# A change to a kernel

A Trainium2 kernel in raw Bass. Each change is traced through the code before it is run; then its result is given, and at the end why.

## The inputs

From the reference program:

~~~python
kernel_name = 'mk_macaron_d1_jaxref_r4_d4a4eb'
~~~

The reference program's inputs, by name, type and shape:

~~~text
L0_attn_x: float32 [2, 2048, 256]
L0_attn_norm_w: float32 [256]
L0_attn_W_in: float32 [1024, 256]
L0_attn_conv_w: float32 [512, 1, 4]
L0_attn_conv_b: float32 [512]
L0_attn_W_dt: float32 [512, 512]
L0_attn_b_dt: float32 [512]
L0_attn_W_B: float32 [16, 512]
L0_attn_W_C: float32 [16, 512]
L0_attn_A_log: float32 [512, 16]
L0_attn_D_param: float32 [512]
L0_attn_W_out: float32 [256, 512]
L0_attn_residual_scale: float32 []
L0_ffn_w1: float32 [1024, 256]
L0_ffn_b1: float32 [1024]
L0_ffn_w2: float32 [256, 1024]
L0_ffn_b2: float32 [256]
~~~

## The kernel

This version passes the check below. Parts that the changes do not touch are left out, as marked.

~~~python
import math
from collections import namedtuple
from contextlib import ExitStack
import concourse.bass as bass
from concourse import mybir
F32 = mybir.dt.float32
F32R = mybir.dt.float32r
ALU = mybir.AluOpType
ACT = mybir.ActivationFunctionType
AX = mybir.AxisListType
P = 128
B, L, D = 2, 2048, 256
E = 512
N = 16
H = 1024
TAPS = 4
KD, KE, KH = D // P, E // P, H // P
TT = 256
TILES = L // TT
G = B * TT // P
COLS = B * TT
S = 10
W = S + 1
ROWS = KE * B * N
CB = 12
CT = CB * S
BLOCKS = -(-L // S)
CHUNKS = -(-BLOCKS // CB)
LP = ((CHUNKS + 1) * CB + 1) * S + 8
HALF = CT // 2
DT_MID, DT_HALF = (0.1 + 0.001) / 2, (0.1 - 0.001) / 2
A_HALF = 5.0
DTA_HALF = 8.0
SHARP = 0.5
CLAMP = 20.0
FIRST = 80 * 1024
# ... lines 37 to 43 stand in the diff
    LAST = TILES - 1
    psT, psR, psD = banks[:, 0:2], banks[:, 2:6], banks[:, 6:8]
    psN = psT.rearrange("p k (h d) -> p (k h) d", d=D)
    g = first.put("g", [P, 2, KH, COLS], F32R)
    xT = first.put("xT", [P, 2, KD, COLS], F32R)
    gf = first.put("gf", [P, GF, COLS])
    xt = first.put("xt", [P, XT, G, D])
    xn = first.put("xn", [P, G, D])
    yT = first.put("yT", [P, KD, COLS])
    x1 = first.put("x1", [P, G, D])
    r = first.put("r", [P, G, D])
    zn = first.put("zn", [P, G, D])
    xbuf = second.put("xbuf", [P, KE, B, TAPS - 1 + TT])
    cv = second.put("cv", [P, KE, COLS])
    win = second.put("win", [P, KD, 2 * E])
    zT = second.put("zT", [P, KD, COLS])
# ... lines 60 to 68 stand in the diff
    wbc = own.put("wbc", [P, KE, 2 * N])
    convw = own.put("convw", [P, KE, TAPS])
    convb = own.put("convb", [P, KE])
    bdt = own.put("bdt", [P, KE])
    normw = own.put("normw", [P, KD])
    dtbias = own.put("dtbias", [P, 1])
    ones = own.put("ones", [P, 1])
    vz, rz, s1, s2 = (own.put(f"ln2_{n}", [P, G]) for n in ("vz", "rz", "s1", "s2"))
    ln1 = Rows(own, sem, "ln1")
    ln2 = Rows(own, sem, "ln2")
    raw1 = sg[:].rearrange("p a c -> p (a c)").rearrange("p (k h) -> p k h", k=KD)
    raw2 = e[:].rearrange("p a (c d) -> p (a c) d", d=D)
    w1n = u[:].rearrange("p a (c d) -> p (a c) d", d=D)
    w2n = dt[:].rearrange("p a c -> p (a c)").rearrange("p (k h) -> p k h", k=KD)
    pad = cv
    raw1_in, raw2_in, w1n_in, w2n_in, b_in, p_in, padded = (
        sem(n) for n in ("raw1_in", "raw2_in", "w1n_in", "w2n_in", "b_in", "p_in", "padded"))
    filled, consts, set_up, pad_zero, halo_done = (
        sem(n) for n in ("filled", "consts", "set_up", "pad_zero", "halo_done"))
    signs, sums, means = (sem(n) for n in ("signs", "sums", "means"))
    xn_ready, t1_done, hi_ready, lo_ready = (sem(n) for n in ("xn_ready", "t1_done", "hi_ready", "lo_ready"))
    ring_done, ring_read = sem("ring_done"), sem("ring_read")
    split_hi, split_lo = sem("split_hi"), sem("split_lo")
    dn_done, yT_ready, t2_done, x1_ready = (sem(n) for n in ("dn_done", "yT_ready", "t2_done", "x1_ready"))
    ln2_steps, rz_ready, r_ready, zn_ready = (sem(n) for n in ("ln2_steps", "rz_ready", "r_ready", "zn_ready"))
    vz_ready = sem("vz_ready")
    t3_done, zT_ready, conv_steps, xc_ready = (sem(n) for n in ("t3_done", "zT_ready", "conv_steps", "xc_ready"))
    abs_done, exp_done, l_ready, sp_ready, th_ready = (
        sem(n) for n in ("abs_done", "exp_done", "l_ready", "sp_ready", "th_ready"))
    dt_ready, u_ready = sem("dt_ready"), sem("u_ready")
    r_out, sg_out, bc_out, dt_out, u_out = (sem(n) for n in ("r_out", "sg_out", "bc_out", "dt_out", "u_out"))
    x_in = [sem(f"x_in{q}") for q in range(XT)]
    xc_out = [sem(f"xc_out{q}") for q in range(2)]
    order = [("up", i, m) for i in range(2) for m in range(KH)]
    for i in range(TILES):
        if i >= 1:
            order.append(("bc", i - 1, 0))
        order += [("x", i, m) for m in range(KE)]
        if 1 <= i < LAST:
            order += [("up", i + 1, m) for m in range(KH)]
        order += [("gate", i, m) for m in range(KE)]
        order += [("dt", i, m) for m in range(KE)]
    order.append(("bc", TILES - 1, 0))
    use = {what: n for n, what in enumerate(order)}
    CONV = KE * TAPS
    def steps(i):
        return bass.ds(i * TT, TT)
    def store(sp, name, tile, done, i):
        sp.dma_start(dram[name][:, :, steps(i)],
                     tile.rearrange("p a (b t) -> p (a b) t", b=B)).then_inc(done, 16)
    def store_dt_u(sp, i):
        sp.wait_ge(dt_ready, i + 1)
        store(sp, "dt", dt[:], dt_out, i)
        sp.wait_ge(u_ready, i + 1)
        store(sp, "u", u[:], u_out, i)
    def exp_v(act, i):
        act.wait_ge(abs_done, i + 1)
        act.activation(e[:], e[:], ACT.Exp, scale=-1.0).then_inc(exp_done, 1)
    def log_v(act, i):
        act.wait_ge(exp_done, i + 1)
        act.activation(e[:], e[:], ACT.Ln, bias=ones[:]).then_inc(l_ready, 1)
# ... lines 130 to 146 left out
    def sync(sp, scan, post):
# ... lines 148 to 183 left out
        sp.dma_start(dram["bc"][:, :, L:LP], zero[0:2 * N, 0:B, :]).then_inc(padded, 16)
        store_r(0)
        for i in range(TILES):
# ... lines 187 to 190 left out
            sp.wait_ge(xc_ready, 2 * (i + 1))
# ... lines 192 to 198 left out
            if i == 3:
                post.load_params(sp)
                sp.wait_ge(padded, 48)
                scan.load_first(sp)
# ... lines 203 to 240 left out
    def tensor(pe):
# ... lines 242 to 262 left out
        def down(i):
            if i >= 1:
                pe.wait_ge(yT_ready, KD * i)
# ... lines 266 to 273 left out
        def turn_y(i):
            pe.wait_ge(yT_ready, KD * (i + 1))
# ... lines 276 to 281 left out
        def turn_zn(i):
            pe.wait_ge(zn_ready, G * (i + 1))
            pe.wait_ge(x1_ready, i + 1)
            for k in range(KD):
                for q in range(G):
                    mm = pe.transpose(psT[:, k, q * P:(q + 1) * P], zn[:, q, k * P:(k + 1) * P], w.ident[:])
                mm.then_inc(t3_done, 1)
# ... lines 289 to 302 left out
        def project_bc(i):
            out = fill(("bc", i, 0))
            for k in range(KE):
                mm = pe.matmul(out[0:2 * N, :], wbc[:, k, :], xc[:, i % 2, k, :],
# ... lines 307 to 318 left out
        for i in range(TILES):
# ... lines 320 to 322 left out
            pe.wait_ge(zT_ready, KD * (i + 1))
# ... lines 324 to 331 left out
            pe.wait_ge(xc_ready, 2 * (i + 1))
# ... lines 333 to 337 left out
    def scalar(act, scan, post):
# ... lines 339 to 353 left out
        def scale_y(i, d):
# ... lines 355 to 357 left out
            act.activation(yT[:, d, :], psD[:, d, :], ACT.Identity, bias=w.b2[:, d:d + 1],
                           scale=w.a2[:, d:d + 1]).then_inc(yT_ready, 1)
        def copy_z(i):
            for k in range(KD):
                act.wait_ge(t3_done, KD * i + k + 1)
                act.activation(zT[:, k, :], psT[:, k, :], ACT.Copy,
                               scale=normw[:, k:k + 1]).then_inc(zT_ready, 1)
# ... lines 365 to 370 left out
        def silu_xc(i):
            for c in range(2):
                act.wait_ge(conv_steps, CONV * i + (c + 1) * KE * TAPS // 2)
# ... lines 374 to 376 left out
                act.activation(xc[:, i % 2, 2 * c:2 * c + 2, :], cv[:, 2 * c:2 * c + 2, :],
                               ACT.Silu).then_inc(xc_ready, 1)
# ... lines 379 to 390 left out
        def copy_bc(i):
# ... lines 392 to 396 left out
            act.activation(bcs[:], src[0:2 * N, :], ACT.Copy).then_inc(ring_read, 1)
# ... lines 398 to 422 left out
        for i in range(TILES):
            copy_z(i)
            if i == LAST:
                scan.tanhs(act, 0, 11, 14)
# ... lines 427 to 432 left out
            else:
                copy_x(i, 0, 1)
                scan.tanhs(act, 0, 14, 16)
                copy_x(i, 1, 2)
                scan.tanhs(act, 0, 16, 18)
                copy_x(i, 2, 3)
                scan.tanhs(act, 0, 18, 20)
                copy_x(i, 3, KE)
                scan.tanhs(act, 0, 20, 33)
# ... lines 442 to 455 left out
            if i == LAST:
                scan.tanhs(act, 0, 33, 36)
            if i >= 1:
                tanh_v(act, i - 1)
            if i == 4:
                scan.decay_rates(act)
# ... lines 462 to 464 left out
            if i == LAST - 1:
# ... lines 466 to 468 left out
                scan.tanhs(act, 0, 0, 3)
                add_bias(i, 2, 3)
                scan.tanhs(act, 0, 3, 7)
                add_bias(i, 3, KE)
                scan.tanhs(act, 0, 7, 11)
        scan.tanhs(act, 0, 36, 50)
# ... lines 475 to 477 left out
        scan.tanhs(act, 0, 50, KE * N)
        tanh_v(act, LAST)
    def vector(dve, scan, post):
# ... lines 481 to 518 left out
        def apply2(i):
            dve.wait_ge(rz_ready, i + 1)
            if i >= 1:
                dve.wait_ge(t3_done, KD * i)
# ... lines 523 to 525 left out
        def convolve(i):
            if i >= 1:
                dve.wait_ge(xc_ready, 2 * i)
            n = CONV * i
            for c0 in range(0, KE, 2):
                for tap in range(TAPS):
                    for c in (c0, c0 + 1):
                        if tap == 0:
                            dve.wait_ge(ring_read, use["x", i, c] + 1)
                        else:
                            dve.wait_ge(conv_steps, n - 1)
                        out = cv[:, c, :].rearrange("p (b t) -> p b t", b=B)
                        src = xbuf[:, c, :, tap:tap + TT]
                        if tap == 0:
                            dve.tensor_scalar(out, src, convw[:, c, 0:1], convb[:, c:c + 1],
                                              ALU.mult, ALU.add).then_inc(conv_steps, 1)
                        else:
                            dve.scalar_tensor_tensor(out=out, in0=src, scalar=convw[:, c, tap:tap + 1],
                                                     in1=out, op0=ALU.mult, op1=ALU.add
                                                     ).then_inc(conv_steps, 1)
                        n += 1
            dve.wait_ge(conv_steps, n)
# ... lines 548 to 551 left out
            dve.wait_ge(sums, 1 if means_of is w.a1 else 2)
            dve.tensor_scalar(means_of[:], means_of[:], size, None, ALU.mult).then_inc(means, 1)
        def abs_v(i):
            dve.wait_ge(ring_read, use["dt", i, KE - 1] + 1)
            dve.wait_ge(dt_ready, i)
            dve.scalar_tensor_tensor(out=e[:], in0=v[:], scalar=-1.0, in1=v[:], op0=ALU.mult,
                                     op1=ALU.max).then_inc(abs_done, 1)
        def add_bias(i):
            dve.wait_ge(ring_read, use["dt", i, 0])
            dve.wait_ge(th_ready, i)
            for m in range(KE):
                dve.wait_ge(ring_done, use["dt", i, m] + 1)
                dve.tensor_scalar(v[:, m, :], psR[:, use["dt", i, m] % RING, :], bdt[:, m:m + 1], None,
                                  ALU.add).then_inc(ring_read, 1)
        dve.memset(pad[:], 0.0).then_inc(pad_zero, 1)
        dve.memset(xbuf[:, :, :, 0:TAPS - 1], 0.0).then_inc(halo_done, 1)
        dve.memset(dtbias[:], -DT_MID * SHARP / (DT_HALF + 1e-8)).then_inc(set_up, 1)
        dve.memset(ones[:], 1.0).then_inc(set_up, 1)
        stats1(0)
        apply1(0)
        dve.wait_ge(w1n_in, 32)
        mean_abs(w1n, w.a1, 1.0 / D)
        low_x(0)
        stats1(1)
        apply1(1)
        split_g(0, 0, KH)
        dve.wait_ge(w2n_in, 16)
        mean_abs(w2n, w.a2, 0.5 / H)
        dve.wait_ge(b_in, 32)
        dve.tensor_scalar(w.b2[:], w.b2[:], 0.5, None, ALU.mult).then_inc(means, 1)
        low_x(1)
        residual(0)
        split_g(1, 0, KH // 2)
        apply2(0)
        split_g(1, KH // 2, KH)
        dve.wait_ge(p_in, 16 * 7)
        dve.wait_ge(padded, 48)
        for i in range(TILES):
            if i + 2 < TILES:
                stats1(i + 2)
                apply1(i + 2)
            if i == LAST:
                abs_v(i - 1)
            convolve(i)
            if 1 <= i < LAST:
                split_g(i + 1, 0, KH)
            if i + 2 < TILES:
                low_x(i + 2)
            if i >= 1:
                softplus(dve, i - 1)
            if i < LAST:
                residual(i + 1)
            if i >= 1:
                dt_u(dve, i - 1)
            if i < LAST:
                apply2(i + 1)
            if i == 4:
                scan.decay_scale(dve)
                post.residual_steps(dve)
        add_bias(LAST)
# ... lines 612 to 621 stand in the diff
RING = 4
DB = 16
GR = NCH // DB
FB = NB - (NB // DB) * DB
DCHUNKS = 1 + NB // DB
AHEAD = 4
DRING = 6
Scan = namedtuple("Scan", """sync gpsimd tensor scalar vector load_first tanhs decay_rates decay_scale
    decay_ready y_out y_copied y_summed inp_ready""")
def chunk_of(j):
    return (0, j) if j < FB else (1 + (j - FB) // DB, (j - FB) % DB)
def blocks_of(c):
    return FB if c == 0 else DB
def first_of(c):
    return 0 if c == 0 else FB + (c - 1) * DB
def scan_stage(nc, dram, w, areas, banks, sem, pre):
    own, first, second = areas
    dtc = own.put("dtc", [P, 2, KE * B, DB * S])
    uc = [own.put(f"uc{k}", [P, KE * B, HALF]) for k in range(2)]
    bc = [own.put(f"bc{q}", [P, 2, B, N, S]) for q in range(RING)]
    a16 = own.put("a16", [P, NCH])
    ones = own.put("sc_ones", [P, P])
    sq = own.put("sc_sq", [P, B, NCH])
    ss = own.put("sc_ss", [P, B])
    nq = own.put("nq", [P, B])
    qs = own.put("qs", [P, B])
    rc = own.put("rc", [P, B])
    u0 = own.put("u0", [P, KE * B, 2])
    b0 = own.put("b0", [P, B, N, 2])
# ... lines 651 to 659 stand in the diff
    a_in, s_in, blk_out, consts = sem("a_in"), sem("s_in"), sem("blk_out"), sem("s_consts")
    dt_in = [sem(f"dt_in{q}") for q in range(2)]
    u_in = [sem(f"u_in{q}") for q in range(2)]
    bc_in = [sem(f"bc_in{q}") for q in range(RING)]
    zeroed, a_steps, tanh_done, decay_ready = (sem(n) for n in ("s_zeroed", "a_steps", "tanh_done", "decay_ready"))
    u_moved, inp_ready, carry_ready, h_ready = (sem(n) for n in ("u_moved", "inp_ready", "carry_ready", "h_ready"))
    sq_ready, sum_ready, q_copied, q_held = (sem(n) for n in ("sq_ready", "sum_ready", "q_copied", "q_held"))
    norm_ready, hc_ready, y_summed, y_copied = (sem(n) for n in ("norm_ready", "hc_ready", "y_summed", "y_copied"))
    y_out = [sem(f"y_out{q}") for q in range(2)]
    def inp(m):
        return psI[m % B][:, 0:NCH * W].rearrange("p (r e) -> p r e", e=W)
    def state(m):
        return h[:, (m // B) % 2, m % B]
    def tanh_rows(c, r):
        k, i = r // GR, r % GR
        held = tb[:, 0:blocks_of(c), k] if c % 2 == 0 else tb[:, k, 0:blocks_of(c)]
        return held[:, :, :, i, :]
    def tanh_block(j, b):
        c, k = chunk_of(j)
        return tb[:, k, :, b] if c % 2 == 0 else tb[:, :, k, b]
    def tile_of(t):
        return min(t // TT, TILES - 1)
    def relayout(sp, c):
        sp.wait_ge(pre.bc_out, 16 * (tile_of((c + 1) * CT) + 1))
        for q in range(2):
            for b in range(B):
                sp.dma_start(
                    dram["blk"][c * CB:(c + 1) * CB, q, b, :, :].rearrange("k n t -> n k t"),
                    dram["bc"][q * N:(q + 1) * N, b, c * CT + 1 - q:c * CT + 1 - q + CT]
                    .rearrange("n (k t) -> n k t", t=S)).then_inc(blk_out, 16)
    def load_dt(sp, c):
        t0, n = first_of(c) * S + 1, blocks_of(c) * S
        sp.wait_ge(pre.dt_out, 16 * (tile_of(t0 + n - 1) + 1))
        sp.dma_start(dtc[:, c % 2, :, 0:n], dram["dt"][:, :, t0:t0 + n]).then_inc(dt_in[c % 2], 16)
    def load_u(sp, g):
        sp.wait_ge(pre.u_out, 16 * (tile_of((g + 1) * HALF) + 1))
        sp.dma_start(uc[g % 2][:], dram["u"][:, :, g * HALF + 1:g * HALF + 1 + HALF]
                     ).then_inc(u_in[g % 2], 16)
    def load_bc(sp, j):
        sp.dma_start(bc[j % RING][:], dram["blk"][j:j + 1].rearrange("o q b n t -> o (q b n t)")
                     .broadcast_to([P, 2 * B * N * S])).then_inc(bc_in[j % RING], 16)
    def load_first(sp):
        sp.dma_start(a16[:], dram["alog"]).then_inc(a_in, 16)
        load_dt(sp, 0)
        relayout(sp, 0)
        load_u(sp, 0)
        load_u(sp, 1)
        load_dt(sp, 1)
        sp.dma_start(u0[:], dram["u"][:, :, 0:2]).then_inc(s_in, 16)
        for b in range(B):
            sp.dma_start(b0[:, b], dram["bc"][0:N, b:b + 1, 0:2].rearrange("n b t -> b n t")
                         .broadcast_to([P, N, 2])).then_inc(s_in, 16)
        sp.wait_ge(blk_out, 64)
        for j in range(RING - 1):
# ... lines 714 to 723 stand in the diff
            if dk == 1 and dc + 2 < DCHUNKS:
                sp.wait_ge(tanh_done, (dc + 1) * NCH)
                load_dt(sp, dc + 2)
            if j == 4:
                pre.store_dt_u(sp, TILES - 1)
            if k == 1 and c + 2 < CHUNKS:
                relayout(sp, c + 2)
            if k % HB == 1 and j // HB + 2 < HALVES:
                sp.wait_ge(u_moved, j // HB + 1)
                load_u(sp, j // HB + 2)
            if j + RING - 1 < NB:
                if (j + RING - 1) % CB == 0:
                    sp.wait_ge(blk_out, ((j + RING - 1) // CB + 1) * 64)
# ... lines 737 to 751 stand in the diff
            b = m % B
            pool.wait_ge(q_copied, m + 1)
            pool.tensor_scalar(qs[:, b:b + 1], nq[:, b:b + 1], 3.0e38, 1.0, ALU.min,
                               ALU.max).then_inc(q_held, 1)
            if m >= B:
                pool.wait_ge(carry_ready, m - B + 1)
            pool.wait_ge(q_held, m + 1)
# ... lines 759 to 770 stand in the diff
                ALU.mult).then_inc(hc_ready, 1)
        for m in range(B):
            norm(m)
        pool.wait_ge(pre.ring_read, len(pre.order))
        pool.wait_ge(pre.sg_out, 16 * TILES)
        pool.wait_ge(pre.xc_out[0], 16 * TILES // 2)
        pool.wait_ge(pre.u_ready, TILES - 1)
        for m in range(UNITS):
            if m + B < UNITS:
                norm(m + B)
            weigh(m)
    def tensor(pe, post):
        def total(m):
            b = m % B
            pe.wait_ge(sq_ready, m + 1)
            if m >= 1:
                pe.wait_ge(q_copied, m)
            pe.matmul(psQ[:, b:b + 1], ones[:], ss[:, b:b + 1], start=True, stop=True).then_inc(sum_ready, 1)
        def move_u(g):
            pe.wait_ge(u_in[g % 2], 16 * (g // 2 + 1))
            if g >= 2:
                pe.wait_ge(inp_ready, (g - 1) * HB * B)
            pe.matmul(psU[:, g % 2, 0:KE * B * HALF], w.ident[:], uc[g % 2][:].rearrange("p a t -> p (a t)"),
# ... lines 794 to 803 stand in the diff
                               start=(n == 0), stop=(n == N - 1))
            if n1 == N:
                mm.then_inc(y_summed, 1)
        pe.wait_ge(consts, 1)
        pe.wait_ge(pre.ring_read, len(pre.order))
        move_u(0)
        for m in range(B):
            total(m)
        for m in range(UNITS):
            if m + B < UNITS:
# ... lines 814 to 824 stand in the diff
            readout(p, n0, N)
    def decay_rates(act):
        act.wait_ge(a_in, 16)
        act.activation(a16[:], a16[:], ACT.Tanh, scale=SHARP / (A_HALF + 1e-8)).then_inc(a_steps, 1)
        act.wait_ge(a_steps, 1)
        act.activation(a16[:], a16[:], ACT.Exp, scale=A_HALF / SHARP).then_inc(a_steps, 1)
    def decay_scale(dve):
        dve.wait_ge(a_steps, 2)
        dve.tensor_scalar(a16[:], a16[:], -SHARP / (DTA_HALF + 1e-8), None, ALU.mult).then_inc(a_steps, 1)
    def tanhs(act, c, lo, hi):
        if lo == 0:
            act.wait_ge(dt_in[c % 2], 16 * (c // 2 + 1))
            if c == 0:
                act.wait_ge(a_steps, 3)
        for r in range(lo, hi):
            if c >= 1 and r // GR < blocks_of(c - 1):
                act.wait_ge(decay_ready, (first_of(c - 1) + r // GR + 1) * B)
            k = r // N
            act.activation(
                tanh_rows(c, r),
                dtc[:, c % 2, k * B:(k + 1) * B, 0:blocks_of(c) * S].rearrange("p b (k e) -> p k b e", e=S),
                ACT.Tanh, scale=a16[:, r:r + 1]).then_inc(tanh_done, 1)
    def scalar(act, pre):
        def squares(m):
            b = m % B
            act.wait_ge(h_ready, m + 1)
            if m >= B:
                act.wait_ge(sum_ready, m - B + 1)
            act.activation(sq[:, b, :], state(m - B)[:, :, S], ACT.Square,
                           accum_out=ss[:, b:b + 1]).then_inc(sq_ready, 1)
        def copy_q(m):
            b = m % B
            act.wait_ge(sum_ready, m + 1)
            if m >= B:
                act.wait_ge(q_held, m - B + 1)
            act.activation(nq[:, b:b + 1], psQ[:, b:b + 1], ACT.Copy).then_inc(q_copied, 1)
        def decays(m):
            j, b = m // B, m % B
            c, k = chunk_of(j)
            if k == 0 and b == 0:
                act.wait_ge(tanh_done, (c + 1) * NCH)
            if m >= DRING:
                act.wait_ge(h_ready, m - DRING + B + 1)
            act.activation(
                decay[:, m % DRING].rearrange("p (g i e) -> p g i e", g=DB, e=W)[:, :, :, 1:],
                tanh_block(j, b), ACT.Exp, scale=DTA_HALF / SHARP).then_inc(decay_ready, 1)
        def carry(m):
            b = m % B
            act.wait_ge(norm_ready, m + 1)
            act.wait_ge(inp_ready, m + 1)
# ... lines 875 to 883 stand in the diff
                           psY[:, 0:KE * B * wide].rearrange("p (c t) -> p c t", t=wide),
                           ACT.Copy).then_inc(y_copied, 1)
        def rows_at(m):
            c, k = chunk_of((m + AHEAD - B) // B)
            if c + 1 >= DCHUNKS:
                return c + 1, []
            half = [k * GR + i for i in range(GR)][m % B * 2:m % B * 2 + 2]
            if k == blocks_of(c) - 1:
                half = [k * GR + i for i in range(GR)] if m % B == 0 else []
            if m == 0:
                half = list(range(GR)) + half
            spare = FB * GR + m - 1
            if c == 0 and FB * GR <= spare < NCH:
                half.append(spare)
            return c + 1, half
        for m in range(B):
            squares(m)
        for m in range(AHEAD):
            decays(m)
            if m < B:
                copy_q(m)
        for m in range(B):
            carry(m)
        for m in range(UNITS):
            c, rows = rows_at(m)
            if m == 1:
# ... lines 910 to 917 stand in the diff
                copy_q(m + B)
            for r in rows[1:]:
                tanhs(act, c, r, r + 1)
            if m + AHEAD < UNITS:
# ... lines 922 to 928 stand in the diff
            j, b = m // B, m % B
            g, o = j // HB, j % HB * S
            if j % HB == 0 and b == 0:
                dve.wait_ge(u_moved, g + 1)
            if b == 0:
                dve.wait_ge(bc_in[j % RING], 16 * (j // RING + 1))
            if m >= B:
                dve.wait_ge(h_ready, m + 1)
            dve.tensor_tensor(
                inp(m)[:, :, 1:].rearrange("p (c n) e -> p c n e", c=KE),
                psU[:, g % 2, 0:KE * B * HALF].rearrange("p (c b t) -> p b c t", b=B, t=HALF)
                [:, b, :, o:o + S].unsqueeze(2).broadcast_to([P, KE, N, S]),
                bc[j % RING][:, 0, b].unsqueeze(1).broadcast_to([P, KE, N, S]),
                ALU.mult).then_inc(inp_ready, 1)
        def scan(m):
            dve.wait_ge(carry_ready, m + 1)
            dve.wait_ge(decay_ready, m + 1)
            if m >= 2 * B:
                dve.wait_ge(hc_ready, m - 2 * B + 1)
            dve.tensor_tensor_scan(state(m).rearrange("p r e -> p (r e)"), decay[:, m % DRING],
                                   psI[m % B][:, 0:NCH * W], 0.0, ALU.mult, ALU.add).then_inc(h_ready, 1)
        dve.wait_ge(pre.xc_ready, 2 * TILES)
        dve.wait_ge(pre.zT_ready, KD * TILES)
        dve.wait_ge(pre.yT_ready, KD * TILES)
        dve.wait_ge(pre.ring_done, pre.turn_of["gate", TILES - 1, KE - 1] + 1)
        dve.memset(decay[:].rearrange("p q (r e) -> p (q r) e", e=W)[:, :, 0], 0.0).then_inc(zeroed, 1)
        dve.wait_ge(s_in, 48)
        for b in range(B):
            dve.tensor_tensor(
                state(b - B)[:, :, S].rearrange("p (c n) -> p c n", c=KE),
                u0[:, :, 0].rearrange("p (c b) -> p b c", b=B)[:, b].unsqueeze(2).broadcast_to([P, KE, N]),
                b0[:, b, :, 0].unsqueeze(1).broadcast_to([P, KE, N]),
                ALU.mult).then_inc(h_ready, 1)
        dve.wait_ge(zeroed, 1)
        pre.softplus(dve, TILES - 1)
        for m in range(B):
            inputs(m)
        pre.dt_u(dve, TILES - 1)
        for m in range(UNITS):
            scan(m)
            if m + B < UNITS:
                inputs(m + B)
            k = UNITS - m
            if k in (18, 16, 14, 12):
                post.skip(dve, 0, (18 - k) // 2)
            if k in (10, 8, 6, 4):
                post.gate(dve, 0, (10 - k) // 2)
    return Scan(sync, gpsimd, tensor, scalar, vector, load_first, tanhs, decay_rates, decay_scale,
                decay_ready, y_out, y_copied, y_summed, inp_ready)
Post = namedtuple("Post", """sync gpsimd tensor scalar vector load_params fetch project residual_scale residual_steps
    skip gate""")
def post_stage(nc, dram, out, w, areas, banks, sem, pre, scan):
    own, first, second = areas
    GF = 4
    psT, psX, psM, psD = banks[:, 0:2], banks[:, 2:4].rearrange("p k (h d) -> p (k h) d", d=D), banks[:, 4:6], banks[:, 6:8]
    dpar = own.put("dpar", [P, KE])
    rscale = own.put("rscale", [P, 1])
    ln = Rows(own, sem, "q_ln")
    ys, xc, sg, r = [], [], [], []
    for q in range(2):
# ... lines 989 to 997 left out
    g = second.put("q_g", [P, 2, KH, COLS], F32R)
    gf = second.put("q_gf", [P, GF, COLS])
    yT = second.put("q_yT", [P, KD, COLS])
    res = second.put("q_res", [P, 2, G, D])
# ... lines 1002 to 1006 left out
    dn_done, yT_ready, t2_done, res_ready = (sem(f"q_{n}") for n in ("dn_done", "yT_ready", "t2_done", "res_ready"))
# ... lines 1008 to 1013 left out
    def fetch(sp, i, what):
# ... lines 1015 to 1017 left out
        if what == "y":
            if i >= 2:
                sp.wait_ge(proj_done, i - 1)
            chunk = min((i + 1) * TT - 1, L - 1) // CT
            for q in range(2):
                sp.wait_ge(scan.y_out[q], 16 * (chunk // 2 + (q <= chunk % 2)))
            load("y", ys, y_in)
        if what == "xc":
            sp.wait_ge(pre.xc_out[i % 2], 16 * (i // 2 + 1))
            load("xc", xc, xc_in)
        if what == "sg":
            sp.wait_ge(pre.sg_out, 16 * (i + 1))
            load("sg", sg, sg_in)
        if what == "r":
# ... lines 1032 to 1035 left out
            sp.wait_ge(pre.r_out, 32 * (i + 1))
# ... lines 1037 to 1046 left out
        for i in range(TILES):
            if i + 2 < TILES:
                for what in ("y", "xc", "sg", "r"):
                    fetch(sp, i + 2, what)
            store(i)
        for q in range(2):
            sp.wait_ge(stored[q], 32 * (TILES // 2))
    def gpsimd(pool):
        def rstd(i):
            pool.wait_ge(ln.var_ready, i + 1)
            if i >= 1:
                pool.wait_ge(xn_ready, G * i)
            pool.tensor_tensor(ln.rs[:], ln.ve[:], w.mhalf[:], ALU.pow).then_inc(ln.rstd_ready, 1)
        for i in range(TILES):
            rstd(i)
    def project(pe, i):
        pe.wait_ge(gated, KE * (i + 1))
        if i == 0:
            pe.wait_ge(w_in, 16)
        if i >= 2:
            pe.wait_ge(res_ready, i - 1)
        for q in range(G):
            for k in range(KE):
                mm = pe.matmul(psX[:, q, :], ys[i % 2][:, k, q * P:(q + 1) * P], wout[:, k, :],
                               start=(k == 0), stop=(k == KE - 1))
        mm.then_inc(proj_done, 1)
    def tensor(pe):
        def turn_xn(i):
            pe.wait_ge(xn_ready, G * (i + 1))
            for k in range(KD):
                for q in range(G):
                    mm = pe.transpose(psT[:, k, q * P:(q + 1) * P], xn[:, q, k * P:(k + 1) * P], w.ident[:])
                mm.then_inc(t1_done, 1)
        def up(i):
            pe.wait_ge(hi_ready, KD * (i + 1))
            pe.wait_ge(lo_ready, KD * (i + 1))
            for m in range(KH):
                if i * KH + m >= 2:
                    pe.wait_ge(gelu_done, i * KH + m - 1)
                for k in range(KD):
                    for half in range(2):
                        mm = pe.matmul(psM[:, m % 2, :], w.s1[:, k, m * P:(m + 1) * P], xT[:, half, k, :],
                                       start=(k == 0 and half == 0), stop=(k == KD - 1 and half == 1))
                mm.then_inc(up_done, 1)
        def down(i):
            pe.wait_ge(split_lo, KH * (i + 1))
            if i >= 1:
                pe.wait_ge(yT_ready, KD * i)
            for d in range(KD):
                for k in range(KH):
                    for half in range(2):
                        mm = pe.matmul(psD[:, d, :], w.s2[:, k, d * P:(d + 1) * P], g[:, half, k, :],
                                       start=(k == 0 and half == 0), stop=(k == KH - 1 and half == 1))
                mm.then_inc(dn_done, 1)
        def turn_y(i):
            pe.wait_ge(yT_ready, KD * (i + 1))
            if i + 1 < TILES:
                pe.wait_ge(x2_ready, i + 2)
            for q in range(G):
                for d in range(KD):
# ... lines 1107 to 1113 stand in the diff
                project(pe, i + 1)
            down(i)
            if i + 1 < TILES:
                turn_xn(i + 1)
            turn_y(i)
    def residual_scale(act):
        act.wait_ge(par_in, 32)
        act.activation(rscale[:], rscale[:], ACT.Exp, scale=-1.0).then_inc(scale_steps, 1)
    def scalar(act):
        def high_x(i):
            for k in range(KD):
                act.wait_ge(t1_done, KD * i + k + 1)
                act.activation(xT[:, 0, k, :], psT[:, k, :], ACT.Copy).then_inc(hi_ready, 1)
        def gelus(i):
            for m in range(KH):
                act.wait_ge(up_done, i * KH + m + 1)
                if i * KH + m >= GF:
                    act.wait_ge(split_lo, i * KH + m - GF + 1)
                act.activation(gf[:, m % GF, :], psM[:, m % 2, :], ACT.Gelu, bias=w.b1[:, m:m + 1],
                               scale=w.a1[:, m:m + 1]).then_inc(gelu_done, 1)
        def scale_y(i):
            if i >= 1:
                act.wait_ge(t2_done, i)
            for d in range(KD):
                act.wait_ge(dn_done, KD * i + d + 1)
# ... lines 1139 to 1144 stand in the diff
            if i + 1 < TILES:
                high_x(i + 1)
    def residual_steps(dve):
        dve.wait_ge(scale_steps, 1)
        dve.tensor_scalar(rscale[:], rscale[:], 1.0, None, ALU.add).then_inc(scale_steps, 1)
        dve.wait_ge(scale_steps, 2)
        dve.reciprocal(rscale[:], rscale[:]).then_inc(scale_steps, 1)
        dve.wait_ge(scale_steps, 3)
        dve.tensor_scalar(rscale[:], rscale[:], 0.5, None, ALU.mult).then_inc(scale_steps, 1)
    def skip(dve, i, k):
        if k == 0:
            dve.wait_ge(y_in[i % 2], 16 * (i // 2 + 1))
            dve.wait_ge(xc_in[i % 2], 16 * (i // 2 + 1))
        dve.scalar_tensor_tensor(out=ys[i % 2][:, k, :], in0=xc[i % 2][:, k, :],
                                 scalar=dpar[:, k:k + 1], in1=ys[i % 2][:, k, :], op0=ALU.mult,
                                 op1=ALU.add).then_inc(skipped, 1)
    def gate(dve, i, k):
        dve.wait_ge(skipped, KE * i + k + 1)
        if k == 0:
            dve.wait_ge(sg_in[i % 2], 16 * (i // 2 + 1))
        dve.tensor_tensor(ys[i % 2][:, k, :], ys[i % 2][:, k, :], sg[i % 2][:, k, :], ALU.mult).then_inc(gated, 1)
    def vector(dve):
        def residual(i):
            dve.wait_ge(proj_done, i + 1)
            dve.wait_ge(r_in[i % 2], 32 * (i // 2 + 1))
            if i >= 2:
                dve.wait_ge(res_ready, i - 1)
            dve.scalar_tensor_tensor(out=x2[:, i % 2], in0=psX[:], scalar=rscale[:], in1=r[i % 2][:],
                                     op0=ALU.mult, op1=ALU.add).then_inc(x2_ready, 1)
            dve.wait_ge(x2_ready, i + 1)
            if i >= 1:
                dve.wait_ge(xn_ready, G * i)
            ln.on_dve(dve, x2[:, i % 2], i, 1e-5)
        def apply(i):
            dve.wait_ge(ln.rstd_ready, i + 1)
            if i >= 1:
                dve.wait_ge(t1_done, KD * i)
            for k in range(G):
                dve.tensor_scalar(xn[:, k, :], x2[:, i % 2, k, :], ln.mv[:, k, 0:1], ln.rs[:, k:k + 1],
                                  ALU.subtract, ALU.mult).then_inc(xn_ready, 1)
        def low_x(i):
            for k in range(KD):
                dve.wait_ge(hi_ready, KD * i + k + 1)
                dve.tensor_tensor(xT[:, 1, k, :], psT[:, k, :], xT[:, 0, k, :].bitcast(F32),
                                  ALU.subtract).then_inc(lo_ready, 1)
        def split_g(i):
            if i >= 1:
                dve.wait_ge(dn_done, KD * i)
            for m in range(KH):
                dve.wait_ge(gelu_done, i * KH + m + 1)
                dve.tensor_copy(g[:, 0, m, :], gf[:, m % GF, :]).then_inc(split_hi, 1)
                dve.wait_ge(split_hi, KH * i + m + 1)
                dve.tensor_tensor(g[:, 1, m, :], gf[:, m % GF, :], g[:, 0, m, :].bitcast(F32),
                                  ALU.subtract).then_inc(split_lo, 1)
        def finish(i):
            dve.wait_ge(t2_done, i + 1)
            if i >= 2:
                dve.wait_ge(stored[i % 2], 32 * (i // 2))
            dve.tensor_tensor(res[:, i % 2], psX[:], x2[:, i % 2], ALU.add).then_inc(res_ready, 1)
        def product(i):
# ... lines 1205 to 1222 left out
class Area:
    def __init__(self, nc, offset, size):
        self.nc, self.offset, self.end = nc, offset, offset + size
    def put(self, name, shape, dtype=F32):
        place = self.part(-(-4 * math.prod(shape[1:]) // 32) * 32)
        return self.nc.alloc_sbuf_tensor_at(name, shape, dtype, offset=place)
    def part(self, size):
        place, self.offset = self.offset, self.offset + size
        assert self.offset <= self.end
        return place
# ... lines 1233 to 1256 left out
def build(nc, dram, out):
    def scratch(name, shape):
        return nc.dram_tensor(f"scratch_{name}", shape, F32, kind="Internal").ap()
    dram = dict(dram)
# ... lines 1261 to 1265 left out
    dram["bc"] = scratch("bc", (2 * N, B, LP))
    dram["blk"] = scratch("blk", (CHUNKS * CB, 2, B, N, S))
    dram["r"] = scratch("r", (B, L, D))
    with ExitStack() as ctx:
# ... lines 1270 to 1273 left out
        first, second = own.part(FIRST), own.part(SECOND)
        def areas():
            return own, Area(nc, first, FIRST), Area(nc, second, SECOND)
        banks = ctx.enter_context(nc.psum_tensor("banks", [P, 8, COLS], F32))
        w = FfnWeights(own)
        pre = pre_stage(nc, dram, w, areas(), banks, sem)
        scan = scan_stage(nc, dram, w, areas(), banks, sem, pre)
        post = post_stage(nc, dram, out, w, areas(), banks, sem, pre, scan)
        nc.all_engine_barrier()
        with nc.Block() as block:
            @block.sync
            def _(sp):
                pre.sync(sp, scan, post)
                scan.sync(sp, pre, post)
                post.sync(sp)
            @block.gpsimd
            def _(pool):
                pre.gpsimd(pool)
                scan.gpsimd(pool)
                post.gpsimd(pool)
            @block.tensor
            def _(pe):
                pre.tensor(pe)
                scan.tensor(pe, post)
                post.tensor(pe)
            @block.scalar
            def _(act):
                pre.scalar(act, scan, post)
                scan.scalar(act, pre)
                post.scalar(act)
            @block.vector
            def _(dve):
                pre.vector(dve, scan, post)
                scan.vector(dve, pre, post)
                post.vector(dve)
def kernel(L0_attn_x, L0_attn_norm_w, L0_attn_W_in, L0_attn_conv_w, L0_attn_conv_b, L0_attn_W_dt, L0_attn_b_dt,
# ... lines 1310 to 1330 left out
    arrays, dram = {}, {}
    for name, x in ins.items():
        x = np.ascontiguousarray(x)
        arrays[f"in_{name}"] = x
        dram[name] = nc.dram_tensor(f"in_{name}", x.shape, mybir.dt.from_np(x.dtype), kind="ExternalInput").ap()
# ... lines 1336 to 1339 left out
~~~

## The check

Each version is built for the chip and then run in the instruction-level simulator with its race detector on. The run must end, and the outputs must be finite and agree with the reference within bounds. A version can fail by a data race, a semaphore race, a deadlock, NaN or inf, wrong values, a read of memory that it has not written, or a refusal by the build. The simulator fills memory that was never written with NaN and refuses most reads of bytes that still belong to an earlier tile.

## Change 1, to the kernel above

~~~diff
--- before.py
+++ after.py
@@ -37,7 +37,7 @@
 SECOND = 96 * 1024
 Pre = namedtuple("Pre", """sync gpsimd tensor scalar vector exp_v log_v tanh_v softplus dt_u store_dt_u order turn_of
     ring_done ring_read sg_out xc_out r_out u_out dt_out bc_out u_ready r_ready x1_ready t2_done t3_done conv_steps xc_ready
-    zT_ready yT_ready v_place""")
+    zT_ready yT_ready dt_place""")
 def pre_stage(nc, dram, w, areas, banks, sem):
     own, first, second = areas
     RING, GF, XT = 4, 4, 3
@@ -60,9 +60,9 @@
     wdt = second.put("wdt", [P, KE, E])
     sg = second.put("sg", [P, KE, COLS])
     xc = second.put("xc", [P, 2, KE, COLS])
-    v_place = second.offset
     v = second.put("v", [P, KE, COLS])
     e = second.put("e", [P, KE, COLS])
+    dt_place = second.offset
     dt = second.put("dt", [P, KE, COLS])
     u = second.put("u", [P, KE, COLS])
     bcs = second.put("bcs", [2 * N, COLS])
@@ -612,10 +612,12 @@
         abs_v(LAST)
     return Pre(sync, gpsimd, tensor, scalar, vector, exp_v, log_v, tanh_v, softplus, dt_u, store_dt_u, order, use,
                ring_done, ring_read, sg_out, xc_out, r_out, u_out, dt_out, bc_out, u_ready, r_ready, x1_ready, t2_done,
-               t3_done, conv_steps, xc_ready, zT_ready, yT_ready, v_place)
+               t3_done, conv_steps, xc_ready, zT_ready, yT_ready, dt_place)
 NB = BLOCKS
 UNITS = NB * B
-PAIRS = -(-NB // 2)
+QB = 4
+QUADS = -(-NB // QB)
+CQ = CB // QB
 NCH = KE * N
 HB = CB // 2
 HALVES = -(-NB // HB)
@@ -651,9 +653,9 @@
     tb = first.put("tb", [P, DB, DB, B, GR, S])
     decay = second.put("decay", [P, DRING, NCH * W])
     h = second.put("h", [P, 2, B, NCH, W])
-    hc = second.put("hc", [P, 2, ROWS, 2 * S])
-    second.part(pre.v_place - second.offset)
     yc = second.put("yc", [P, 2, KE * B, CT])
+    hc = second.put("hc", [P, 2, ROWS, QB * S])
+    assert second.offset <= pre.dt_place
     psI = [banks[:, 0:2].rearrange("p k c -> p (k c)"), banks[:, 6:8].rearrange("p k c -> p (k c)")]
     psU = banks[:, 2:4]
     psQ, psY = banks[:, 4], banks[:, 5]
@@ -714,10 +716,10 @@
             load_bc(sp, j)
         relayout(sp, 1)
     def sync(sp, pre, post):
-        def store_y(c, pairs):
-            sp.wait_ge(y_copied, c * HB + pairs)
-            sp.dma_start(dram["y"][:, :, c * CT:c * CT + pairs * 2 * S],
-                         yc[:, c % 2, :, 0:pairs * 2 * S]).then_inc(y_out[c % 2], 16)
+        def store_y(c, quads):
+            sp.wait_ge(y_copied, c * CQ + quads)
+            sp.dma_start(dram["y"][:, :, c * CT:c * CT + quads * QB * S],
+                         yc[:, c % 2, :, 0:quads * QB * S]).then_inc(y_out[c % 2], 16)
         for j in range(NB):
             c, k = j // CB, j % CB
             dc, dk = chunk_of(j)
@@ -737,15 +739,15 @@
                 if j > 0:
                     sp.wait_ge(hc_ready, j * B)
                 load_bc(sp, j + RING - 1)
-            if k == 2 and c > 0:
-                store_y(c - 1, HB)
+            if k == QB + 2 and c > 0:
+                store_y(c - 1, CQ)
             if dc == DCHUNKS - 1 and dk in (3, 5, 6, 8, 10, 11, 13, 14):
                 sp.wait_ge(decay_ready, (j - 1) * B)
                 post.fetch(sp, dk // 10, {3: "y", 5: "xc", 6: "sg", 8: "r", 10: "y", 11: "xc", 13: "sg", 14: "r"}[dk])
-        last = (PAIRS - 1) // HB
-        if (NB - 1) % CB < 2:
-            store_y(last - 1, HB)
-        store_y(last, PAIRS - last * HB)
+        last = (QUADS - 1) // CQ
+        if (NB - 1) % CB < QB + 2:
+            store_y(last - 1, CQ)
+        store_y(last, QUADS - last * CQ)
     def gpsimd(pool):
         pool.memset(ones[:], 1.0 / CLAMP ** 2).then_inc(consts, 1)
         def norm(m):
@@ -759,12 +761,12 @@
             pool.tensor_tensor(rc[:, b:b + 1], qs[:, b:b + 1], w.mhalf[:, 0:1], ALU.pow).then_inc(norm_ready, 1)
         def weigh(m):
             j, b = m // B, m % B
-            pl = j // 2
+            pl = j // QB
             pool.wait_ge(h_ready, m + B + 1)
-            if b == 0 and j % 2 == 0 and pl >= 2:
+            if b == 0 and j % QB == 0 and pl >= 2:
                 pool.wait_ge(y_summed, pl - 1)
             pool.tensor_tensor(
-                hc[:, pl % 2, :, j % 2 * S:(j % 2 + 1) * S]
+                hc[:, pl % 2, :, j % QB * S:(j % QB + 1) * S]
                 .rearrange("p (c b n) e -> p c b n e", c=KE, b=B)[:, :, b],
                 state(m)[:, :, 0:S].rearrange("p (c n) e -> p c n e", c=KE),
                 bc[j % RING][:, 1, b].unsqueeze(1).broadcast_to([P, KE, N, S]),
@@ -794,10 +796,10 @@
                       start=True, stop=True).then_inc(u_moved, 1)
         def readout(p, n0, n1):
             if n0 == 0:
-                pe.wait_ge(hc_ready, min((p + 1) * 2 * B, UNITS))
+                pe.wait_ge(hc_ready, min((p + 1) * QB * B, UNITS))
                 if p >= 1:
                     pe.wait_ge(y_copied, p)
-            wide = 2 * S if 2 * p + 1 < NB else S
+            wide = min(QB, NB - p * QB) * S
             for n in range(n0, n1):
                 rhs = hc[:, p % 2].rearrange("p (c n) t -> p c n t", n=N)[:, :, n, 0:wide]
                 mm = pe.matmul(psY[:, 0:KE * B * wide], w.ident[:], rhs,
@@ -814,11 +816,11 @@
                 total(m + B)
             if m % (HB * B) == 4 and m // (HB * B) + 1 < HALVES:
                 move_u(m // (HB * B) + 1)
-            p, quarter = (m - 4) // 4, m % 4
+            p, part, each = m // (QB * B) - 1, m % (QB * B), N // (QB * B)
             if p >= 0:
-                readout(p, quarter * 4, quarter * 4 + 4)
-        for p in range((UNITS - 4) // 4, PAIRS):
-            n0 = (UNITS % 4) * 4 if p == (UNITS - 4) // 4 else 0
+                readout(p, part * each, (part + 1) * each)
+        for p in range(UNITS // (QB * B) - 1, QUADS):
+            n0 = UNITS % (QB * B) * N // (QB * B) if p == UNITS // (QB * B) - 1 else 0
             if n0:
                 pe.wait_ge(inp_ready, UNITS)
                 post.project(pe, 0)
@@ -875,9 +877,9 @@
             act.activation(inp(m)[:, :, 0], state(m - B)[:, :, S], ACT.Copy,
                            scale=rc[:, b:b + 1]).then_inc(carry_ready, 1)
         def copy_y(p):
-            wide = 2 * S if 2 * p + 1 < NB else S
-            c, o = p // HB, p % HB * 2 * S
-            if p % HB == 0 and c >= 2:
+            wide = min(QB, NB - p * QB) * S
+            c, o = p // CQ, p % CQ * QB * S
+            if p % CQ == 0 and c >= 2:
                 act.wait_ge(y_out[c % 2], 16 * (c // 2))
             act.wait_ge(y_summed, p + 1)
             act.activation(yc[:, c % 2, :, o:o + wide],
@@ -910,8 +912,8 @@
                 act.wait_ge(pre.r_out, 32 * TILES)
             if m + B < UNITS:
                 squares(m + B)
-            if m % 4 == 0 and m >= 8:
-                copy_y((m - 8) // 4)
+            if m % (QB * B) == 0 and m >= 2 * QB * B:
+                copy_y(m // (QB * B) - 2)
             for r in rows[:1]:
                 tanhs(act, c, r, r + 1)
             if m + B < UNITS:
@@ -922,7 +924,7 @@
                 decays(m + AHEAD)
             if m + B < UNITS:
                 carry(m + B)
-        for p in range((UNITS - 1 - 8) // 4 + 1, PAIRS):
+        for p in range((UNITS - 1) // (QB * B) - 1, QUADS):
             copy_y(p)
     def vector(dve, pre, post):
         def inputs(m):
@@ -1107,7 +1109,7 @@
                     mm = pe.transpose(psX[:, q, d * P:(d + 1) * P], yT[:, d, q * P:(q + 1) * P], w.ident[:])
             mm.then_inc(t2_done, 1)
         turn_xn(0)
-        pe.wait_ge(scan.y_copied, PAIRS)
+        pe.wait_ge(scan.y_copied, QUADS)
         for i in range(TILES):
             up(i)
             if i + 1 < TILES:
@@ -1139,6 +1141,8 @@
                 act.activation(yT[:, d, :], psD[:, d, :], ACT.Identity, bias=w.b2[:, d:d + 1],
                                scale=w.a2[:, d:d + 1]).then_inc(yT_ready, 1)
         high_x(0)
+        for q in range(2):
+            act.wait_ge(scan.y_out[q], 16 * ((CHUNKS + 1 - q) // 2))
         for i in range(TILES):
             gelus(i)
             scale_y(i)
~~~

### Trace

1. The hunks in order.
- Pre exports `dt_place` in place of `v_place`.
- `dt_place` is taken after `e` in the second area.
- `QB`, `QUADS` and `CQ` replace `PAIRS`.
- `yc` and `hc` swap places, `hc` doubles, and an assert replaces the skip to `v`.
- `store_y` counts quads, and its trigger moves to `k == QB + 2`.
- `weigh` uses `j // QB`.
- `readout` and the PE loop use eight units per quad.
- `copy_y` and its trigger change, and post waits for `QUADS`.
- Post's scalar gains two waits on `scan.y_out`.

2. Constants. BLOCKS = NB = 205, UNITS = 410, CHUNKS = 18, QUADS = 52, CQ = 3. The last quad, p = 51, holds one block, so `wide` = 10. In PSUM a full quad takes 8 * 40 = 320 floats of bank 5, within 512. No operand breaks a rule.

3. Is the PE sequence complete? At m = 8, p = 0 and part = 0 give n 0..2; m = 15 gives n 14..16 and increments `y_summed`. At m = 408 and 409, p = 50 covers n 0..4. The tail runs `range(50, 52)` with n0 = 410 % 8 * 16 // 8 = 4, so p = 50 covers 4..16 and p = 51 covers 0..16. Nothing is skipped or repeated.

4. Does ACT cover every quad? In the loop m = 16 gives `copy_y(0)` and m = 408 gives `copy_y(49)`. The tail is `range(409 // 8 - 1, 52)`, which is 50 and 51. Complete.

5. Can it deadlock?
- `readout(p)` starts at m = 8p+8 and waits for `y_copied` ≥ p.
- ACT runs `copy_y(p-1)` at the same m, after `squares(m + B)`, and waits for `y_summed` ≥ p, which PE reached at m = 8p+7.
- `weigh(8*pl)` waits for `y_summed` ≥ pl-1, reached by PE at m = 8*pl-1. That point needs scans only to 8*pl-1, and scan 8*pl-1 needs `hc_ready` 8*pl-4, which is earlier.
- `store_y(c-1, 3)` at j = 12c+6 waits for `copy_y(3c-1)`, issued at ACT m = 24c+8. SP has already issued bc loads past block 12c+6, so units to m = 24c+13 can run.

No cycle appears.

6. The end of `store_y`: last = 51 // 3 = 17, and (205-1) % 12 = 0 is below 6, so `store_y(16, 3)` and then `store_y(17, 1)` run. The latter writes y columns 2040..2080, where the earlier version reached 2060. The shape of `dram["y"]` is in lines left out. The extra SBUF columns 10..39 of `yc` slot 1 were written by chunk 15, so they are stale but not unwritten, and they lie beyond L as far as the result is concerned.

7. Now the bytes of the second area, pre stage: xbuf 0..8288, cv ..16480, win ..24672, zT ..28768, wdt ..36960, sg ..45152, xc ..61536 (slot 0 45152..53344, slot 1 53344..61536), v ..69728, e ..77920 = `dt_place`. Scan stage: decay 0..16896, h ..28160, then before the change hc 28160..48640 and yc 61536..69216. After it: yc 28160..35840 and hc 2*128*40*4 = 40960 bytes, 35840..76800. The assert holds, since 76800 is below 77920.

8. What does each new overlay cover? `yc` covers the end of zT and most of wdt. Those are read by PE, whose results were drained before `pool.wait_ge(pre.ring_read, len(pre.order))`. ACT reaches `copy_y(0)` only after `y_summed`, which follows pool's `hc_ready`. Closed. `hc` covers the end of wdt, sg, both xc slots, v and most of e.

9. Are v and e free when `weigh` reaches them? hc slot 1 starts at 56320 and is first written by `weigh(8)`. `softplus(LAST)`, `tanh_v(LAST)` and `dt_u(LAST)` use v and e. DVE issues `pre.dt_u(dve, TILES - 1)` before scan(0), and `weigh` waits for `h_ready`. The waits inside `dt_u` are not printed; tanh on ACT presumably feeds it through `th_ready`. This seems ordered, at least through later scans.

10. Is xc slot 1 free? Before the change hc ended at 48640, inside xc slot 0, and pool's waits fit that exactly: `pool.wait_ge(pre.xc_out[0], 16 * TILES // 2)` and `pool.wait_ge(pre.u_ready, TILES - 1)`. The first covers the stores of even tiles. The second covers the u of tile 6, the last user of slot 0. Neither line is touched by the diff.

11. With the new layout hc slot 0 is 35840..56320, so it runs 2976 bytes into xc slot 1. Row 110 (c = 3, b = 0, n = 14) starts at 35840 + 110*160 = 53440. `weigh(0)` with b = 0 writes rows 96..111, so the first weigh already writes bytes of xc slot 1. `weigh(1)` writes rows 112..127 there, and hc slot 1 covers the remaining bytes from `weigh(8)` on.

12. Who still reads slot 1? Tile 7 (LAST, odd) puts its xc there, and SP stores it with increments on `xc_out[1]`; its completion is `xc_out[1]` = 64. Pool never waits on `xc_out[1]`. `sg_out` of 128 is another DMA's semaphore, and the Trainium skill's DMA page says a later DMA's completion tells nothing of an earlier one's, even on one queue. Could another engine carry the order? DVE's start of scan waits on `xc_ready`, `zT_ready`, `yT_ready`, `ring_done` and `s_in`. ACT waits on `r_out`. `silu_xc(7)` can need only tile 5's store (48). Post's fetch of tile 1 asks 16, and only late. No printed line waits for 64 before `weigh(0)`.

13. A second reader: the u product of `dt_u(LAST)` presumably multiplies by xc of tile 7, slot 1. Its completion is `u_ready` = 8, while pool waits for 7. Only DVE queue order before scan(0) stands between, and scan(0) has no wait on `u_ready`. The skill's VectorE page says an unheld next op may start before the earlier one ends, so this is a weaker second gap.

14. Post's new waits: `y_out` counts 16*9 for both parities. Nine even and nine odd chunks are stored by `scan.sync`, so they are met, and they order gf and g writes after the reads of `yc`. Whether `x2`, written after the early `project(0)`, lies on the larger hc is in lines left out.

15. Forecast. The counting is sound, so neither a hang nor wrong indexing is expected. The first fault met is pool's `weigh(0)` writing xc slot 1 with nothing ordering it after tile 7's store DMA, whose `xc_out[1]` Pool never awaits. In time the DMA may well be done, so values would stay right, but a detector that asks for ordering should report the pair. A hidden wait in `pre.sync` or pre's gpsimd is what could save it.

Verdict before the run: it fails with a data race (chance of passing: 20 in 100).

### Result

The version passed the check.

## Why change 1 passed

A near version failed with a data race:

~~~text
RaceCondition: Single-core race (core 0)
WRITE(q_gf_137) without proper synchronization with prior op READ(yc_116) that updates y_out1 to 144, but this WRITE only waited on y_out1 >= 128. The prior op is SDMA packets on HWDGE queue of SP (qSPDynamicHW) engines 0,1,2,3,4,5,6,7,8,9,10,11,12,13,14,15 (#446 on engine 0).
Prior Instruction I-1020 :  SP DMACopy wait:S[y_copied]>=52 out=[dt.float32@scratch_y_set+2040:[[2298, 1024], [1, 1], [1, 40]]] in=[dt.float32@yc_116_set+960:[[1920, 128], [120, 8], [1, 40]]] queue=qSPDynamicHW mode=Copy oob_is_err=True cce_op=AluOpType.bypass single_packet=False ant_dge_precooked=False  update:S[y_out1]+=16
[cut]
~~~

From that version to this one:

~~~diff
--- before.py
+++ after.py
@@ -1142,4 +1142,6 @@
                                scale=w.a2[:, d:d + 1]).then_inc(yT_ready, 1)
         high_x(0)
+        for q in range(2):
+            act.wait_ge(scan.y_out[q], 16 * ((CHUNKS + 1 - q) // 2))
         for i in range(TILES):
             gelus(i)
~~~

The tightest place is the new home of `yc`. In the second area, `decay` and `h` end at 28160, so `yc` holds 28160..35840 and its slot 1 holds 32000..35840. In the post stage `q_g` takes 0..32768 and `q_gf` 32768..40960, if the lines left out put nothing in the second area before them. ACT's Gelu writes then land on bytes that the last y store may still be reading, and the message names this pair.

The near version lacked only the two added lines and failed exactly there. The store of chunk 17, after `y_copied` reached 52, raises `y_out1` to 144. ACT's strongest earlier wait was `act.wait_ge(y_out[c % 2], 16 * (c // 2))` in `copy_y` for c = 17, which is 128. The added `act.wait_ge(scan.y_out[q], 16 * ((CHUNKS + 1 - q) // 2))` gives 144 for both parities. DVE's writes to `q_g` in `split_g` follow through `gelu_done`.

The deciding rule, from code and message: an engine may overwrite the source of an SP store only after a wait that shows that store complete; here that is the wait for the store's own full count.

For `hc` over xc slot 1, the likely guard is `pool.wait_ge(pre.sg_out, 16 * TILES)`, if tile 7's sg store is issued after its xc store. On the skill's DMA page the increment is strongly ordered per SDMA engine, and 128-partition transfers use all 16.

On a chip. No chip run of this version is shown, and a pass in the simulator leaves that open.

The trace in hindsight. Step 12 went wrong: "a later DMA's completion tells nothing of an earlier one's, even on one queue". The page says that of a later k = 1 DMA against an earlier k = 16 one. It also says that each engine's increment lands only after that engine's earlier writes. The tiles of xc and sg span 128 partitions, so k = 16 is to be expected for both stores, though the lines that issue them are not printed. The step dismissed `sg_out` of 128 without checking k. The order of the two stores is not printed, so the finding should have stayed a possibility rather than the ranked first fault. Step 15 built on it with "a detector that asks for ordering should report the pair", and the passing run reports no such pair.

Step 13's gap, which the step itself called weaker, did not show either. The skill has VectorE's queue as strict FIFO, and `weigh(0)` waits for `h_ready` from scan(0), issued after `dt_u`; the passing run reports no race there.

Step 14 did reach the real hazard and closed it with the right lines, but did not recount that ACT otherwise had only 128, which shows the waits are essential.

To carry over. When a buffer moves under a later stage's tiles, compare the final count of the DMA that reads it with the largest count the new writer's engine has awaited. Before calling a later DMA's semaphore useless, check whether both DMAs are on one queue and use the same engines.
